# A change to a kernel

A Trainium2 kernel in Tile. Each change is traced through the code before it is run; then its result is given, and at the end why.

## The inputs

From the reference program:

~~~python
kernel_name = 'mk_xattn_ffn_d1_seqx_r2_5da952'
~~~

The reference program's inputs, by name, type and shape:

~~~text
x: float32 [16, 512, 512]
ctx_2048: float32 [16, 512, 1024]
mask_BxS2_if0: int32 [16, 512]
L0_xattn_W_in: float32 [512, 512]
L0_xattn_b_in: float32 [512]
L0_xattn_g_res: float32 [512]
L0_xattn_g_init: float32 [1024]
L0_ffn_W_r: float32 [512, 512]
L0_ffn_W_k: float32 [512, 512]
L0_ffn_W_v: float32 [512, 512]
L0_ffn_mu_r: float32 [512]
L0_ffn_mu_k: float32 [512]
~~~

## The kernel

This version passes the check below.

~~~python
import math
from contextlib import ExitStack
import numpy as np
import concourse.bass as bass
import concourse.tile as tile
from concourse import mybir
from concourse._compat import with_exitstack
F32 = mybir.dt.float32
F32R = mybir.dt.float32r
F16 = mybir.dt.float16
BF16 = mybir.dt.bfloat16
I32 = mybir.dt.int32
AF = mybir.ActivationFunctionType
ALU = mybir.AluOpType
AX = mybir.AxisListType
PSUM = bass.MemoryType.PSUM
DRAM = bass.MemoryType.DRAM
P = 128
T = 512
D = 512
DG = 1024
NJ = 4
NC = 4
EPSILON = 0.001
BCOEF = float(np.exp(np.float32(-EPSILON)))
ADEC = -math.expm1(-EPSILON)
@with_exitstack
def block_kernel(
    ctx: ExitStack,
    tc: tile.TileContext,
    x: bass.AP,
    xT: bass.AP,
    cx: bass.AP,
    mask: bass.AP,
    winT: bass.AP,
    brow: bass.AP,
    ginit: bass.AP,
    wrT: bass.AP,
    wkT: bass.AP,
    wvT: bass.AP,
    cols_d: bass.AP,
    consts_d: bass.AP,
    tri_d: bass.AP,
    out: bass.AP,
):
    nc = tc.nc
    NB = x.shape[0]
    cpool = ctx.enter_context(tc.tile_pool(name="cpool", bufs=1))
    wpool = ctx.enter_context(tc.tile_pool(name="wpool", bufs=1))
    xpool = ctx.enter_context(tc.tile_pool(name="xpool", bufs=3))
    rpool = ctx.enter_context(tc.tile_pool(name="rpool", bufs=2))
    apool = ctx.enter_context(tc.tile_pool(name="apool", bufs=4))
    gpool = ctx.enter_context(tc.tile_pool(name="gpool", bufs=5))
    hpool = ctx.enter_context(tc.tile_pool(name="hpool", bufs=4))
    tpool = ctx.enter_context(tc.tile_pool(name="tpool", bufs=2))
    spool = ctx.enter_context(tc.tile_pool(name="spool", bufs=3))
    dpool = ctx.enter_context(tc.tile_pool(name="dpool", bufs=3, space=DRAM))
    ps_mm = ctx.enter_context(tc.tile_pool(name="ps_mm", bufs=3, space=PSUM))
    ps_tr = ctx.enter_context(tc.tile_pool(name="ps_tr", bufs=4, space=PSUM))
    ps_c = ctx.enter_context(tc.tile_pool(name="ps_c", bufs=1, space=PSUM))
    x_of, raw_of, xh_of, mv_of, rs_of, s_of, cx_of, sq_of = ({} for _ in range(8))
    pc_of, pa_of, pk_of, pr_of, pw_of, tr_of, pm_of = ({} for _ in range(7))
    r2_of, y_of, pv_of, m_of, kr_of, ka_of, sg_of = ({} for _ in range(7))
    def load_raw(b):
        raw_of[b] = []
        for h in range(2):
            t = rpool.tile([P, 2, T], F32, tag="raw", name=f"raw{b}_{h}")
            nc.sync.dma_start(
                t, xT[b].rearrange("(p cc) t -> p cc t", cc=NC)[:, 2 * h : 2 * h + 2]
            )
            raw_of[b].append(t)
    def load_x(b):
        t = xpool.tile([P, NJ, D], F32, tag="x", name=f"x{b}")
        nc.sync.dma_start(t, x[b].rearrange("(p j) d -> p j d", j=NJ))
        x_of[b] = t
    def load_ctx(b, j):
        t = gpool.tile([P, DG], F32, tag="cx", name=f"cx{b}_{j}")
        nc.sync.dma_start(t, cx[b].rearrange("(p j) d -> p j d", j=NJ)[:, j])
        cx_of[(b, j)] = t
    tri = cpool.tile([P, P], F16, name="tri")
    ones = cpool.tile([P, P], F16, name="ones")
    consts = cpool.tile([P, 3, P], F32, name="consts")
    iota, scan_m, ident = consts[:, 0], consts[:, 1], consts[:, 2]
    b_bc = cpool.tile([P, D], F32, name="b_bc")
    g_bc = cpool.tile([P, D], F32, name="g_bc")
    cols = cpool.tile([P, 3, NC], F32, name="cols")
    g_c, mu = cols[:, 0], cols[:, 1:3]
    om = cpool.tile([P, 2, NC], F32, name="om")
    msk = cpool.tile([P, NC, NB], I32, name="msk")
    mhalf = cpool.tile([P, NJ], F32, name="mhalf")
    plug = cpool.tile([P, NB, NJ], I32, name="plug")
    wh, wl, wstage = {}, {}, {}
    def load_w(nm, src, tag):
        wstage[nm] = []
        for h in range(2):
            t = hpool.tile([P, 2, D], F32, tag=tag, name=f"ws{nm}{h}")
            for g in range(2):
                nc.sync.dma_start(t[:, g], src[:, 2 * h + g])
            wstage[nm] += [t[:, 0], t[:, 1]]
        wh[nm] = wpool.tile([P, NC, D], F32R, name=f"wh{nm}")
        wl[nm] = wpool.tile([P, NC, D], F32R, name=f"wl{nm}")
    def split_w(nm, c, eng):
        src = wstage[nm][c]
        nc.scalar.copy(wh[nm][:, c], src)
        eng.tensor_tensor(wl[nm][:, c], src, wh[nm][:, c].bitcast(F32), ALU.subtract)
    def prep_wa_mean():
        gm = tpool.tile([P, NC, P], F32, tag="pv", name="gm")
        nc.vector.tensor_scalar(
            gm, g_c.unsqueeze(2).broadcast_to([P, NC, P]), 1.0 / D, None, ALU.mult
        )
        pm = ps_mm.tile([P, D], F32, tag="mm", name="pm")
        for c in range(NC):
            nc.tensor.matmul(
                pm, gm[:, c], wstage["a"][c], start=(c == 0), stop=(c == NC - 1)
            )
        pm_of["a"] = pm
    def prep_wa(c):
        w = wstage["a"][c]
        nc.vector.scalar_tensor_tensor(
            w, w, g_c[:, c : c + 1], pm_of["a"], ALU.mult, ALU.subtract
        )
        split_w("a", c, nc.vector)
    hj = cpool.tile([P, 2, NC, NB], F32, name="hj")
    ohj = cpool.tile([P, NC, NB, NJ], F16, name="ohj")
    lh_of = []
    def limbs():
        lm = tpool.tile([P, NC, 3, NB], I32, tag="pv", name="lm")
        nc.vector.tensor_scalar(lm[:, :, 0], msk, 2047, None, ALU.bitwise_and)
        nc.vector.tensor_scalar(
            lm[:, :, 1], msk, 11, 2047, ALU.arith_shift_right, ALU.bitwise_and
        )
        nc.vector.tensor_scalar(lm[:, :, 2], msk, 22, None, ALU.arith_shift_right)
        lh = tpool.tile([P, NC, 3, NB], F16, tag="kr", name="lh")
        nc.vector.tensor_copy(lh, lm)
        lh_of.append(lh)
    def boundaries():
        lh = lh_of.pop()
        pc = ps_tr.tile([P, NC, 3, NB], F32, tag="tr", name="pcum")
        for c in range(NC):
            for k in range(c + 1):
                nc.tensor.matmul(
                    pc[:, c], tri if k == c else ones, lh[:, k], start=(k == 0), stop=(k == c)
                )
        cum = tpool.tile([P, 3, NC, NB], I32, tag="kr", name="cum")
        for w in range(3):
            nc.vector.tensor_copy(cum[:, w], pc[:, :, w])
        for w, sh in ((1, 11), (2, 22)):
            nc.vector.tensor_scalar(cum[:, w], cum[:, w], sh, None, ALU.logical_shift_left)
        neg = tpool.tile([P, NC, NB], I32, tag="sg", name="neg")
        v = cum[:, 0]
        nc.vector.memset(neg, -1)
        for t in (cum[:, 1], cum[:, 2], msk, neg):
            nc.gpsimd.tensor_tensor(v, v, t, ALU.add)
        nc.vector.tensor_scalar(neg, v, 31, T, ALU.arith_shift_right, ALU.bitwise_and)
        nc.gpsimd.tensor_tensor(v, v, neg, ALU.add)
        nc.vector.tensor_scalar(cum[:, 1], v, 2, None, ALU.arith_shift_right)
        nc.vector.tensor_scalar(cum[:, 2], v, 3, None, ALU.bitwise_and)
        nc.vector.tensor_copy(hj, cum[:, 1:3])
        nc.vector.tensor_tensor(
            ohj,
            hj[:, 1].unsqueeze(3).broadcast_to([P, NC, NB, NJ]),
            iota[:, 0:NJ].unsqueeze(1).unsqueeze(1).broadcast_to([P, NC, NB, NJ]),
            ALU.is_equal,
        )
    def make_plug(b0, n):
        cp = ps_c.tile([P, n * (NJ + 1)], F32, tag="c", name=f"cp{b0}")
        cnt = cp[:, : n * NJ].rearrange("p (b j) -> p b j", j=NJ)
        pb = cp[:, n * NJ :]
        for b in range(b0, b0 + n):
            ohp = tpool.tile([P, NC, P], F16, tag="pv", name=f"ohp{b}")
            nc.vector.tensor_tensor(
                ohp,
                hj[:, 0, :, b].unsqueeze(2).broadcast_to([P, NC, P]),
                iota.unsqueeze(1).broadcast_to([P, NC, P]),
                ALU.is_equal,
            )
            for c in range(NC):
                nc.tensor.matmul(
                    cnt[:, b - b0], ohp[:, c], ohj[:, c, b], start=(c == 0), stop=(c == NC - 1)
                )
        bm = spool.tile([P, n, NJ], F16, tag="bm", name=f"bm{b0}", bufs=1)
        nc.vector.tensor_scalar(bm, cnt, 1.0, None, ALU.min)
        for j in range(1, NJ):
            nc.vector.tensor_tensor(bm[:, :, j], bm[:, :, j], bm[:, :, j - 1], ALU.add)
        nc.tensor.matmul(pb, tri, bm[:, :, NJ - 1], start=True, stop=True)
        pf = spool.tile([P, n, NJ], F32, tag="pf", name=f"pf{b0}", bufs=1)
        nc.vector.tensor_tensor(pf, bm, pb.unsqueeze(2).broadcast_to([P, n, NJ]), ALU.add)
        nc.vector.tensor_scalar(pf, pf, -1.0, 0.0, ALU.add, ALU.max)
        nc.vector.tensor_copy(plug[:, b0 : b0 + n], pf)
    def x_hi(b, c, tag="xh"):
        pool = apool if tag == "xh" else hpool
        t = pool.tile([P, 2, T], F32R, tag=tag, name=f"xh{b}_{c}")
        nc.scalar.copy(t[:, 0], raw_of[b][c // 2][:, c % 2])
        xh_of[b, c] = t
    def x_lo(b, c, eng):
        t = xh_of[b, c]
        eng.tensor_tensor(
            t[:, 1], raw_of[b][c // 2][:, c % 2], t[:, 0].bitcast(F32), ALU.subtract
        )
    def stat1(b, j):
        if j == 0:
            mv_of[b] = (
                spool.tile([P, NJ, 6], F32, tag="st", name=f"st{b}"),
                spool.tile([P, NJ, 2], F32, tag="mv", name=f"mv{b}"),
            )
        st, mv = mv_of[b]
        nc.vector.bn_stats(st[:, j], x_of[b][:, j])
        nc.vector.bn_aggr(mv[:, j], st[:, j])
    def stat1_end(b):
        _, mv = mv_of.pop(b)
        rs = spool.tile([P, NJ], F32, tag="rs", name=f"rs{b}")
        nc.vector.tensor_scalar(rs, mv[:, :, 1], 1.0 + 1e-5, 1e-10, ALU.mult, ALU.add)
        nc.gpsimd.tensor_tensor(rs, rs, mhalf, ALU.pow)
        rs_of[b] = rs
        nc.gpsimd.dma_start(
            x_of[b], b_bc.unsqueeze(1).broadcast_to([P, NJ, D]), accum_op=ALU.add
        )
    def sq(b, j):
        if j == 0:
            sq_of[b] = spool.tile([P, NJ], F32, tag="sq", name=f"sq{b}")
        jk = tpool.tile([P, DG], BF16, tag="junk", name=f"jk{b}_{j}", bufs=1)
        nc.scalar.activation(jk, cx_of[b, j], AF.Square, accum_out=sq_of[b][:, j : j + 1])
    def sq_end(b):
        nc.vector.tensor_scalar(sq_of[b], sq_of[b], 1.0 / DG, 1e-5, ALU.mult, ALU.add)
        nc.gpsimd.tensor_tensor(sq_of[b], sq_of[b], mhalf, ALU.pow)
    def scan_u(b, j):
        u = cx_of[b, j][:, :D]
        nc.vector.scalar_tensor_tensor(
            u, u, sq_of[b][:, j : j + 1], g_bc, ALU.mult, ALU.mult
        )
        if j:
            nc.vector.scalar_tensor_tensor(
                u, cx_of[b, j - 1][:, :D], ADEC, u, ALU.mult, ALU.add
            )
    def scan_mm(b):
        pc = ps_c.tile([P, D], F32, tag="c", name=f"pc{b}")
        nc.tensor.matmul(pc, scan_m, cx_of[b, NJ - 1][:, :D], start=True, stop=True)
        pc_of[b] = pc
        s_of[b] = dpool.tile([T, D], F32, tag="dr", name=f"dr{b}")
    def scan_s(b, j):
        u = cx_of[b, j][:, :D]
        nc.vector.scalar_tensor_tensor(u, pc_of[b], ADEC ** (j + 1), u, ALU.mult, ALU.add)
        nc.sync.dma_start(s_of[b].rearrange("(p j) d -> p j d", j=NJ)[:, j], u)
    def mm3(ps, lh, rh):
        n = 0
        for q, w in ((0, 0), (1, 0), (0, 1)):
            for c in range(NC):
                nc.tensor.matmul(
                    ps, lh(c, q, w), rh(c, q, w), start=(n == 0), stop=(n == 3 * NC - 1)
                )
                n += 1
    W2 = lambda nm, w: (wh, wl)[w][nm]
    def a_mm(b, j, pool=None):
        pool, tag = pool or (ps_mm, "mm")
        ps = pool.tile([P, D], F32, tag=tag, name=f"pa{b}_{j}")
        sl = slice(j * P, (j + 1) * P)
        mm3(ps, lambda c, q, w: xh_of[b, c][:, q, sl], lambda c, q, w: W2("a", w)[:, c])
        pa_of[b, j] = ps
    def a_end(b, j):
        xt = x_of[b][:, j]
        nc.vector.scalar_tensor_tensor(
            xt, pa_of.pop((b, j)), rs_of[b][:, j : j + 1], xt, ALU.mult, ALU.add
        )
    def gather(b, j):
        nc.gpsimd.indirect_dma_start(
            out=x_of[b][:, j],
            out_offset=None,
            in_=s_of[b],
            in_offset=bass.IndirectOffsetOnAxis(ap=plug[:, b, j : j + 1], axis=0),
            compute_op=ALU.add,
        )
    def stat2(b, j):
        st = spool.tile([P, 6], F32, tag="st2", name=f"st2{b}_{j}", bufs=4)
        mv = spool.tile([P, 2], F32, tag="mv2", name=f"mv2{b}_{j}", bufs=4)
        r = spool.tile([P, 2], F32, tag="r2", name=f"r2{b}_{j}", bufs=4)
        nc.vector.bn_stats(st, x_of[b][:, j])
        nc.vector.bn_aggr(mv, st)
        nc.vector.tensor_scalar(r[:, 0:1], mv[:, 1:2], 1e-5, None, ALU.add)
        nc.gpsimd.tensor_tensor(r[:, 0:1], r[:, 0:1], mhalf[:, 0:1], ALU.pow)
        r2_of[b, j] = (mv, r)
    def norm2(b, j):
        mv, r = r2_of.pop((b, j))
        nc.vector.scalar_tensor_tensor(
            r[:, 1:2], mv[:, 0:1], -1.0, r[:, 0:1], ALU.mult, ALU.mult
        )
        y = tpool.tile([P, D], F32, tag="y", name=f"y{b}_{j}")
        nc.scalar.activation(
            y, x_of[b][:, j], AF.Identity, scale=r[:, 0:1], bias=r[:, 1:2]
        )
        y_of[b, j] = y
    def transp(b, j):
        if j == 0:
            tr_of[b] = [
                ps_tr.tile([P, T], F32, tag="tr", name=f"tr{b}_{c}") for c in range(NC)
            ]
        y = y_of.pop((b, j))
        for c in range(NC):
            nc.tensor.transpose(
                tr_of[b][c][:, j * P : (j + 1) * P], y[:, c * P : (c + 1) * P], ident
            )
    def mix_prev(b, w, c):
        pt, o = tr_of[b][c], om[:, w, c : c + 1]
        pv = tpool.tile([P, T], F32, tag="pv", name=f"pv{b}_{w}_{c}")
        nc.vector.memset(pv[:, 0:1], 0.0)
        nc.scalar.activation(pv[:, P:], pt[:, : T - P], AF.Copy, scale=o)
        nc.scalar.activation(pv[:, 1:P], pt[:, T - P : T - 1], AF.Copy, scale=o)
        pv_of[b, w, c] = pv
    def mix(b, w, c):
        pv = pv_of[b, w, c]
        nc.vector.scalar_tensor_tensor(
            pv, tr_of[b][c], mu[:, w, c : c + 1], pv, ALU.mult, ALU.add
        )
        t = hpool.tile([P, 2, T], F32R, tag=f"m{w}", name=f"m{b}_{w}_{c}")
        nc.scalar.copy(t[:, 0], pv)
        m_of[b, w, c] = t
    def mix_lo(b, w, c):
        t = m_of[b, w, c]
        nc.vector.tensor_tensor(
            t[:, 1], pv_of.pop((b, w, c)), t[:, 0].bitcast(F32), ALU.subtract
        )
    def k_mm(b, d):
        ps = ps_mm.tile([P, T], F32, tag="mm", name=f"pk{b}_{d}")
        sl = slice(d * P, (d + 1) * P)
        mm3(ps, lambda c, q, w: W2("k", w)[:, c, sl], lambda c, q, w: m_of[b, 1, c][:, q])
        pk_of[b, d] = ps
    def k_relu(b, d):
        kr = tpool.tile([P, T], F32, tag="kr", name=f"kr{b}_{d}")
        nc.scalar.activation(kr, pk_of[b, d], AF.Relu)
        kr_of[b, d] = kr
    def k_sq(b, d):
        kr = kr_of[b, d]
        nc.vector.scalar_tensor_tensor(kr, pk_of.pop((b, d)), 0.0, kr, ALU.max, ALU.mult)
        t = hpool.tile([P, 2, T], F32R, tag="ka", name=f"ka{b}_{d}")
        nc.scalar.copy(t[:, 0], kr)
        ka_of[b, d] = t
    def k_lo(b, d, eng):
        t = ka_of[b, d]
        eng.tensor_tensor(t[:, 1], kr_of.pop((b, d)), t[:, 0].bitcast(F32), ALU.subtract)
    def r_mm(b, j):
        ps = ps_mm.tile([P, D], F32, tag="mm", name=f"pr{b}_{j}")
        sl = slice(j * P, (j + 1) * P)
        mm3(ps, lambda c, q, w: m_of[b, 0, c][:, q, sl], lambda c, q, w: W2("r", w)[:, c])
        pr_of[b, j] = ps
    def r_sig(b, j):
        sg = tpool.tile([P, D], F32, tag="sg", name=f"sg{b}_{j}")
        nc.scalar.activation(sg, pr_of.pop((b, j)), AF.Sigmoid)
        sg_of[b, j] = sg
    def v_mm(b, j):
        ps = ps_mm.tile([P, D], F32, tag="mm", name=f"pw{b}_{j}")
        sl = slice(j * P, (j + 1) * P)
        mm3(ps, lambda c, q, w: ka_of[b, c][:, q, sl], lambda c, q, w: W2("v", w)[:, c])
        pw_of[b, j] = ps
    def v_end(b, j):
        sg = sg_of.pop((b, j))
        nc.vector.tensor_tensor(sg, pw_of.pop((b, j)), sg, ALU.mult)
        nc.gpsimd.tensor_tensor(x_of[b][:, j], x_of[b][:, j], sg, ALU.add)
    def store(b, j0, j1):
        nc.sync.dma_start(
            out[b].rearrange("(p j) d -> p j d", j=NJ)[:, j0:j1], x_of[b][:, j0:j1]
        )
    DVE, POOL = nc.vector, nc.gpsimd
    nc.vector.memset(mhalf, -0.5)
    nc.vector.memset(ones, 1.0)
    warm = spool.tile([P, NJ], F32, tag="sq", name="warm")
    nc.scalar.activation(warm, mhalf, AF.Sigmoid)
    wsrc = {
        "a": winT.rearrange("(p cc) e -> p cc e", cc=NC),
        "k": wkT.rearrange("(cc p) e -> p cc e", p=P),
        "r": wrT.rearrange("(cc p) e -> p cc e", p=P),
        "v": wvT.rearrange("(cc p) e -> p cc e", p=P),
    }
    NA = min(3, NB)
    nc.scalar.dma_start(cols, cols_d)
    load_w("a", wsrc["a"], "ka")
    nc.scalar.dma_start(msk, mask)
    nc.scalar.dma_start(tri, tri_d)
    load_raw(0)
    for j in range(NJ):
        load_ctx(0, j)
    nc.scalar.dma_start(consts, consts_d)
    nc.scalar.dma_start(g_bc, ginit[0:D].partition_broadcast(P))
    load_x(0)
    nc.scalar.dma_start(b_bc, brow.partition_broadcast(P))
    if NA > 1:
        load_raw(1)
        load_x(1)
    load_w("k", wsrc["k"], "ka")
    if NA > 2:
        load_x(2)
    limbs()
    prep_wa_mean()
    x_hi(0, 0)
    x_hi(0, 1)
    x_lo(0, 0, POOL)
    x_lo(0, 1, POOL)
    for c in range(NC):
        prep_wa(c)
        if c < 2:
            x_hi(0, c + 2)
            x_lo(0, c + 2, POOL)
    for j in range(NJ):
        a_mm(0, j, (ps_tr, "tr"))
    boundaries()
    make_plug(0, 1)
    nc.vector.tensor_scalar(om, mu, -1.0, 1.0, ALU.mult, ALU.add)
    nc.vector.tensor_scalar(g_bc, g_bc, BCOEF, None, ALU.mult)
    for j in range(NJ):
        sq(0, j)
    sq_end(0)
    for j in range(NJ):
        scan_u(0, j)
    scan_mm(0)
    if NA > 1:
        for c in range(NC):
            x_hi(1, c, "m1")
            x_lo(1, c, POOL)
    for j in range(NJ):
        stat1(0, j)
    stat1_end(0)
    for j in range(NJ):
        scan_s(0, j)
    if NA > 2:
        load_raw(2)
    load_w("r", wsrc["r"], "ka")
    if NA > 1:
        for j in range(NJ):
            a_mm(1, j)
            if j == 1:
                for q in range(NJ):
                    a_end(0, q)
                    gather(0, q)
            if j == 2:
                for q in range(NJ):
                    stat1(1, q)
                stat1_end(1)
                a_end(1, 0)
                a_end(1, 1)
        for j in (2, 3):
            a_end(1, j)
    else:
        for q in range(NJ):
            a_end(0, q)
            gather(0, q)
    if NA > 2:
        for c in range(NC):
            x_hi(2, c)
            x_lo(2, c, POOL)
    for c in range(NC):
        split_w("k", c, POOL)
    for j in range(NJ):
        stat2(0, j)
    for j in range(NJ):
        norm2(0, j)
        transp(0, j)
        if NA > 2:
            a_mm(2, j)
            if j == 0:
                for q in range(NJ):
                    stat1(2, q)
                stat1_end(2)
            else:
                a_end(2, j - 1)
    load_w("v", wsrc["v"], "ka")
    for j in range(NJ):
        if NB > 1:
            load_ctx(1, j)
    if NB > 3:
        load_raw(3)
    mix_prev(0, 1, 0)
    for c in range(NC):
        mix(0, 1, c)
        if c + 1 < NC:
            mix_prev(0, 1, c + 1)
        mix_lo(0, 1, c)
    if NA > 2:
        a_end(2, 3)
    for nm in "rv":
        for c in range(NC):
            split_w(nm, c, POOL)
    if NB > 1:
        make_plug(1, NB - 1)
    for i in range(NB):
        n1, n2, n3 = i + 1 < NB, i + 2 < NB, i + 3 < NB
        xa = n1 and i >= 2
        ka_eng = POOL if i < 2 else DVE
        for s in range(16):
            if s < 4:
                k_mm(i, s)
            elif s < 8:
                if xa:
                    a_mm(i + 1, s - 4)
            elif s % 2 == 0:
                r_mm(i, (s - 8) // 2)
            else:
                v_mm(i, (s - 8) // 2)
            if s == 0:
                if i:
                    v_end(i - 1, 3)
                    store(i - 1, 2, 4)
                    if n2:
                        load_x(i + 2)
                mix_prev(i, 0, 0)
                mix(i, 0, 0)
                mix_lo(i, 0, 0)
            if 1 <= s <= 4:
                k_relu(i, s - 1)
                if s < 4:
                    mix_prev(i, 0, s)
                k_sq(i, s - 1)
                if s < 4:
                    mix(i, 0, s)
                k_lo(i, s - 1, ka_eng)
                if s < 4:
                    mix_lo(i, 0, s)
            if n1 and i < 2:
                b = i + 1
                if s == 0:
                    for j in range(NJ):
                        sq(b, j)
                    sq_end(b)
                if 1 <= s <= 4:
                    scan_u(b, s - 1)
                if s == 4:
                    scan_mm(b)
                    for j in range(NJ):
                        scan_s(b, j)
                        if i + 2 < NB:
                            load_ctx(i + 2, j)
                    for j in range(NJ):
                        gather(b, j)
            if n2 and i:
                b = i + 2
                d = 8 if i == 1 else 0
                if d <= s < d + 4:
                    sq(b, s - d)
                    if s == d + 3:
                        sq_end(b)
                d = 11 if i == 1 else 4
                if d <= s < d + 4:
                    scan_u(b, s - d)
                    if s == d + 3:
                        scan_mm(b)
                if i == 1 and s == 15:
                    for j in range(NJ):
                        scan_s(b, j)
                        if n3:
                            load_ctx(i + 3, j)
                if i > 1 and 8 <= s < 12:
                    scan_s(b, s - 8)
                    if n3:
                        load_ctx(i + 3, s - 8)
            if xa and 5 <= s <= 8:
                a_end(i + 1, s - 5)
                gather(i + 1, s - 5)
            if n1 and 7 <= s <= 10:
                stat2(i + 1, s - 7)
            if n1 and 8 <= s <= 11:
                norm2(i + 1, s - 8)
                if s % 2:
                    transp(i + 1, s - 9)
                    transp(i + 1, s - 8)
            if n2 and i and 9 <= s <= 12:
                x_hi(i + 2, s - 9)
                x_lo(i + 2, s - 9, DVE)
                if s == 12 and n3:
                    load_raw(i + 3)
            if s >= 9:
                if s % 2:
                    r_sig(i, (s - 9) // 2)
                else:
                    v_end(i, (s - 10) // 2)
            if s == 13:
                store(i, 0, 2)
            if n1 and 12 <= s <= 15:
                mix_prev(i + 1, 1, s - 12)
                mix(i + 1, 1, s - 12)
                mix_lo(i + 1, 1, s - 12)
            if i and n2 and s >= 12:
                stat1(i + 2, s - 12)
                if s == 15:
                    stat1_end(i + 2)
    v_end(NB - 1, 3)
    store(NB - 1, 2, 4)
def prepare(inputs):
    A = {k: np.asarray(v) for k, v in inputs.items()}
    x = A["x"]
    NB = x.shape[0]
    c32 = np.ascontiguousarray
    q = np.arange(P)
    dlt = q[None, :] - q[:, None] - 1
    with np.errstate(under="ignore"):
        sc = np.where(dlt >= 0, np.exp(math.log(ADEC) * 4.0 * np.maximum(dlt, 0)), 0.0)
    return {
        "x": c32(x),
        "xT": c32(x.reshape(NB, P, NJ, D).transpose(0, 3, 2, 1)).reshape(NB, D, T),
        "cx": c32(A["ctx_2048"]),
        "mask": c32(A["mask_BxS2_if0"].reshape(NB, NC, P).transpose(2, 1, 0)),
        "winT": c32(A["L0_xattn_W_in"].T),
        "brow": c32(A["L0_xattn_b_in"]),
        "ginit": c32(A["L0_xattn_g_init"]),
        "wrT": c32(A["L0_ffn_W_r"].T),
        "wkT": c32(A["L0_ffn_W_k"].T),
        "wvT": c32(A["L0_ffn_W_v"].T),
        "cols_d": c32(
            np.stack(
                [
                    A["L0_xattn_g_res"].reshape(P, NC),
                    A["L0_ffn_mu_r"].reshape(NC, P).T,
                    A["L0_ffn_mu_k"].reshape(NC, P).T,
                ],
                axis=1,
            )
        ),
        "consts_d": np.stack(
            [np.tile(q.astype(np.float32), (P, 1)), sc.astype(np.float32), np.eye(P, dtype=np.float32)],
            axis=1,
        ),
        "tri_d": (q[:, None] < q[None, :]).astype(np.float16),
    }
def kernel(**inputs):
    import concourse.bacc as bacc
    from concourse.bass_utils import run_bass_kernel_spmd
    arrays = prepare(inputs)
    nc = bacc.Bacc("TRN2", target_bir_lowering=False, num_devices=1)
    args = {
        k: nc.dram_tensor(k, v.shape, mybir.dt.from_np(v.dtype), kind="ExternalInput").ap()
        for k, v in arrays.items()
    }
    o = nc.dram_tensor("out", arrays["x"].shape, F32, kind="ExternalOutput").ap()
    with tile.TileContext(nc) as tc:
        block_kernel(tc, **args, out=o)
    r = run_bass_kernel_spmd(nc, [arrays], core_ids=[0])
    return r.results[0]["out"]
~~~

## The check

Each version is built for the chip and then run in the instruction-level simulator with its race detector on. The run must end, and the outputs must be finite and agree with the reference within bounds. A version can fail by a data race, a semaphore race, a deadlock, NaN or inf, wrong values, a read of memory that it has not written, or a refusal by the build. The simulator fills memory that was never written with NaN and refuses most reads of bytes that still belong to an earlier tile. Tile gives a tile its slot at its first write; tiles of one tag take their slots in the order in which the code first writes them, while other ready work may be reordered; a deadlock over slots is found when the kernel is built.

## Change 1, to the kernel above

~~~diff
--- before.py
+++ after.py
@@ -16,6 +16,7 @@
 PSUM = bass.MemoryType.PSUM
 DRAM = bass.MemoryType.DRAM
 P = 128
+ENGINES = ("tensor", "vector", "scalar", "gpsimd", "sync")
 T = 512
 D = 512
 DG = 1024
@@ -24,6 +25,18 @@
 EPSILON = 0.001
 BCOEF = float(np.exp(np.float32(-EPSILON)))
 ADEC = -math.expm1(-EPSILON)
+class InOrder:
+    def __init__(self, tc):
+        for name in ENGINES:
+            setattr(self, name, InOrderEngine(tc, getattr(tc.nc, name)))
+class InOrderEngine:
+    def __init__(self, tc, engine):
+        self._tc, self._engine = tc, engine
+    def __getattr__(self, name):
+        op = getattr(self._engine, name)
+        def issue(*args, **kwargs):
+            return self._tc.keep_in_program_order(op(*args, **kwargs))
+        return issue
 @with_exitstack
 def block_kernel(
     ctx: ExitStack,
@@ -43,7 +56,7 @@
     tri_d: bass.AP,
     out: bass.AP,
 ):
-    nc = tc.nc
+    nc = InOrder(tc)
     NB = x.shape[0]
     cpool = ctx.enter_context(tc.tile_pool(name="cpool", bufs=1))
     wpool = ctx.enter_context(tc.tile_pool(name="wpool", bufs=1))
@@ -99,10 +112,12 @@
             wstage[nm] += [t[:, 0], t[:, 1]]
         wh[nm] = wpool.tile([P, NC, D], F32R, name=f"wh{nm}")
         wl[nm] = wpool.tile([P, NC, D], F32R, name=f"wl{nm}")
-    def split_w(nm, c, eng):
-        src = wstage[nm][c]
-        nc.scalar.copy(wh[nm][:, c], src)
-        eng.tensor_tensor(wl[nm][:, c], src, wh[nm][:, c].bitcast(F32), ALU.subtract)
+    def hi_w(nm, c):
+        nc.scalar.copy(wh[nm][:, c], wstage[nm][c])
+    def lo_w(nm, c, eng):
+        eng.tensor_tensor(
+            wl[nm][:, c], wstage[nm][c], wh[nm][:, c].bitcast(F32), ALU.subtract
+        )
     def prep_wa_mean():
         gm = tpool.tile([P, NC, P], F32, tag="pv", name="gm")
         nc.vector.tensor_scalar(
@@ -119,7 +134,7 @@
         nc.vector.scalar_tensor_tensor(
             w, w, g_c[:, c : c + 1], pm_of["a"], ALU.mult, ALU.subtract
         )
-        split_w("a", c, nc.vector)
+        hi_w("a", c)
     hj = cpool.tile([P, 2, NC, NB], F32, name="hj")
     ohj = cpool.tile([P, NC, NB, NJ], F16, name="ohj")
     lh_of = []
@@ -135,7 +150,7 @@
         lh_of.append(lh)
     def boundaries():
         lh = lh_of.pop()
-        pc = ps_tr.tile([P, NC, 3, NB], F32, tag="tr", name="pcum")
+        pc = ps_c.tile([P, NC, 3, NB], F32, tag="c", name="pcum")
         for c in range(NC):
             for k in range(c + 1):
                 nc.tensor.matmul(
@@ -206,15 +221,18 @@
         st, mv = mv_of[b]
         nc.vector.bn_stats(st[:, j], x_of[b][:, j])
         nc.vector.bn_aggr(mv[:, j], st[:, j])
-    def stat1_end(b):
+    def stat1_end(b, dma=True):
         _, mv = mv_of.pop(b)
         rs = spool.tile([P, NJ], F32, tag="rs", name=f"rs{b}")
         nc.vector.tensor_scalar(rs, mv[:, :, 1], 1.0 + 1e-5, 1e-10, ALU.mult, ALU.add)
         nc.gpsimd.tensor_tensor(rs, rs, mhalf, ALU.pow)
         rs_of[b] = rs
-        nc.gpsimd.dma_start(
-            x_of[b], b_bc.unsqueeze(1).broadcast_to([P, NJ, D]), accum_op=ALU.add
-        )
+        if dma:
+            nc.gpsimd.dma_start(
+                x_of[b], b_bc.unsqueeze(1).broadcast_to([P, NJ, D]), accum_op=ALU.add
+            )
+    def add_b(b, j, eng):
+        eng.tensor_tensor(x_of[b][:, j], x_of[b][:, j], b_bc, ALU.add)
     def sq(b, j):
         if j == 0:
             sq_of[b] = spool.tile([P, NJ], F32, tag="sq", name=f"sq{b}")
@@ -370,12 +388,14 @@
         "v": wvT.rearrange("(cc p) e -> p cc e", p=P),
     }
     NA = min(3, NB)
+    J = range(NJ)
+    MM, TR = (ps_mm, "mm"), (ps_tr, "tr")
     nc.scalar.dma_start(cols, cols_d)
     load_w("a", wsrc["a"], "ka")
     nc.scalar.dma_start(msk, mask)
     nc.scalar.dma_start(tri, tri_d)
     load_raw(0)
-    for j in range(NJ):
+    for j in J:
         load_ctx(0, j)
     nc.scalar.dma_start(consts, consts_d)
     nc.scalar.dma_start(g_bc, ginit[0:D].partition_broadcast(P))
@@ -386,86 +406,85 @@
         load_x(1)
     load_w("k", wsrc["k"], "ka")
     if NA > 2:
-        load_x(2)
+        load_raw(2)
+    nc.vector.tensor_scalar(om, mu, -1.0, 1.0, ALU.mult, ALU.add)
     limbs()
     prep_wa_mean()
-    x_hi(0, 0)
-    x_hi(0, 1)
-    x_lo(0, 0, POOL)
-    x_lo(0, 1, POOL)
+    boundaries()
+    make_plug(0, 1)
+    for c in range(NC):
+        x_hi(0, c)
+        x_lo(0, c, POOL)
+    nc.vector.tensor_scalar(g_bc, g_bc, BCOEF, None, ALU.mult)
     for c in range(NC):
         prep_wa(c)
-        if c < 2:
-            x_hi(0, c + 2)
-            x_lo(0, c + 2, POOL)
-    for j in range(NJ):
-        a_mm(0, j, (ps_tr, "tr"))
-    boundaries()
-    make_plug(0, 1)
-    nc.vector.tensor_scalar(om, mu, -1.0, 1.0, ALU.mult, ALU.add)
-    nc.vector.tensor_scalar(g_bc, g_bc, BCOEF, None, ALU.mult)
-    for j in range(NJ):
-        sq(0, j)
+        if c:
+            lo_w("a", c - 1, DVE)
+        if c % 2:
+            sq(0, c // 2)
+    lo_w("a", 3, DVE)
+    a_mm(0, 0, MM)
+    sq(0, 2)
+    sq(0, 3)
     sq_end(0)
-    for j in range(NJ):
+    a_mm(0, 1, MM)
+    a_mm(0, 2, MM)
+    for j in J:
         scan_u(0, j)
-    scan_mm(0)
+    a_mm(0, 3, TR)
     if NA > 1:
         for c in range(NC):
             x_hi(1, c, "m1")
             x_lo(1, c, POOL)
-    for j in range(NJ):
+    for j in J:
         stat1(0, j)
-    stat1_end(0)
-    for j in range(NJ):
+    scan_mm(0)
+    stat1_end(0, dma=False)
+    for j in J:
+        add_b(0, j, POOL)
+    for j in J:
         scan_s(0, j)
+    if NA > 1:
+        a_mm(1, 0, TR)
+    for j in J:
+        a_end(0, j)
     if NA > 2:
-        load_raw(2)
+        load_x(2)
     load_w("r", wsrc["r"], "ka")
+    for c in range(NC):
+        hi_w("k", c)
     if NA > 1:
-        for j in range(NJ):
-            a_mm(1, j)
-            if j == 1:
-                for q in range(NJ):
-                    a_end(0, q)
-                    gather(0, q)
-            if j == 2:
-                for q in range(NJ):
-                    stat1(1, q)
-                stat1_end(1)
-                a_end(1, 0)
-                a_end(1, 1)
-        for j in (2, 3):
-            a_end(1, j)
-    else:
-        for q in range(NJ):
-            a_end(0, q)
-            gather(0, q)
+        for j in J:
+            stat1(1, j)
+        stat1_end(1, dma=False)
+        a_mm(1, 1, TR)
+        a_mm(1, 2, TR)
+        a_mm(1, 3, MM)
+    for j in J:
+        gather(0, j)
     if NA > 2:
         for c in range(NC):
             x_hi(2, c)
-            x_lo(2, c, POOL)
-    for c in range(NC):
-        split_w("k", c, POOL)
-    for j in range(NJ):
+            x_lo(2, c, DVE)
+        a_mm(2, 0)
+        a_mm(2, 1)
+    for j in J:
+        if NA > 1:
+            add_b(1, j, POOL)
+            a_end(1, j)
         stat2(0, j)
-    for j in range(NJ):
-        norm2(0, j)
-        transp(0, j)
-        if NA > 2:
-            a_mm(2, j)
-            if j == 0:
-                for q in range(NJ):
-                    stat1(2, q)
-                stat1_end(2)
-            else:
-                a_end(2, j - 1)
-    load_w("v", wsrc["v"], "ka")
-    for j in range(NJ):
-        if NB > 1:
-            load_ctx(1, j)
-    if NB > 3:
-        load_raw(3)
+        if j:
+            norm2(0, j - 1)
+            transp(0, j - 1)
+    norm2(0, 3)
+    transp(0, 3)
+    if NA > 2:
+        a_mm(2, 2)
+        for j in J:
+            stat1(2, j)
+        stat1_end(2, dma=False)
+        for j in J:
+            add_b(2, j, POOL)
     mix_prev(0, 1, 0)
     for c in range(NC):
         mix(0, 1, c)
@@ -473,10 +492,23 @@
             mix_prev(0, 1, c + 1)
         mix_lo(0, 1, c)
     if NA > 2:
-        a_end(2, 3)
+        a_end(2, 0)
+        a_mm(2, 3)
+    for c in range(NC):
+        lo_w("k", c, POOL)
+    load_w("v", wsrc["v"], "ka")
+    if NB > 3:
+        load_raw(3)
+    if NB > 1:
+        for j in J:
+            load_ctx(1, j)
+    if NA > 2:
+        for j in J[1:]:
+            a_end(2, j)
     for nm in "rv":
         for c in range(NC):
-            split_w(nm, c, POOL)
+            hi_w(nm, c)
+            lo_w(nm, c, POOL)
     if NB > 1:
         make_plug(1, NB - 1)
     for i in range(NB):
~~~

### Trace

1. The diff in order.
 - `ENGINES`, `InOrder` and `InOrderEngine` pass every engine call's result to `tc.keep_in_program_order`.
 - `nc = InOrder(tc)`.
 - `split_w` becomes `hi_w` (scalar) and `lo_w`, writing `wh` and `wl` from `wstage`.
 - `pcum` moves from `ps_tr` "tr" to `ps_c` "c" (bufs=1).
 - `stat1_end` gains `dma`, and `add_b` adds `b_bc` to `x_of[b][:, j]`.
 - `J`, `MM` and `TR` are new names.
 - `load_raw(2)` takes the early place of `load_x(2)`, which moves after `scan_s(0)`. `om`, `boundaries` and `make_plug(0, 1)` move up.
 - The prologue for batches 0 to 2 is reordered over tags mm(3), tr(4), c(1), ka(4), m1(4), xh(4), raw(2) and cx(5).
 - The main loop's text is unchanged, but its calls now run through the wrapper.

2. The wrapper. Every `nc.` use in the body is `nc.<engine>.<op>(...)` on tensor, vector, scalar, gpsimd or sync, and all five are set. `DVE, POOL = nc.vector, nc.gpsimd` are wrappers too, so `eng.tensor_tensor` is covered. Pools come from `tc`. The body of `keep_in_program_order` is not shown. It is read as an order per engine; that part stays open. Under it, the question is whether any queue waits on a release that stands behind it.

3. raw, two slots, on the sync queue. `load_raw(0)` fills both. `load_raw(1)` waits for `x_lo(0, c)`, which needs scalar copies and POOL work fed only by `load_raw(0)` and the earlier `load_w("a")`. `load_raw(2)` waits for `x_lo(1, c)`. Does anything before `x_lo(1)` need a sync DMA behind `load_raw(2)`? POOL first runs the adds of `boundaries`, `x_lo(0)` and the `sq_end(0)` power. Those use msk (scalar queue), raw0 and cx0, all issued ahead. The `scan_s(0)` stores stand behind but feed only the gathers. No cycle.

4. Tag c, one slot. The order is pcum, cp0, pc0, cp1. pcum ends at the three `tensor_copy(cum[:, w], ...)` on vector, issued before anything that needs cp0. cp0 ends at `pf`, and pc0 at `scan_s(0, 3)`. Each release precedes the next writer. pcum needs 4*3*NB*4 = 48*NB bytes of one bank, as before, and its groups run one after another, so a later `first_mm` clears only the bits of finished groups (the Trainium skill, PSUM page: bits, not data).

5. Tag mm, three slots. The order is pm, pa0_0, pa0_1, pa0_2, pa1_3, pa2_0, pa2_1, pa2_2, pa2_3.
 - pa0_2 takes pm's slot after `prep_wa(3)`.
 - pa1_3, pa2_0 and pa2_1 take those of pa0_0 to pa0_2 after `a_end(0, 0..2)`, issued earlier on vector.
 - pa2_2 needs `a_end(1, 3)`, in trip j=3 before it.
 - pa2_3 needs `a_end(2, 0)`, on the line above it.

 Closed.

6. Tag tr, four slots: pa0_3, pa1_0, pa1_1, pa1_2, then tr0_0 to tr0_3. `transp(0, 0)` is issued in trip j=1, when only `a_end(0, 3)`, `a_end(1, 0)` and `a_end(1, 1)` have been issued. Its fourth transpose writes tr0_3, whose slot holds pa1_2 until `a_end(1, 2)` in trip j=2. Is that a deadlock? PE stops there. Vector goes on to `a_end(1, 2)`, which needs `add_b(1, 2)` on POOL, rs1, and `a_mm(1, 2)`, already ahead on PE. Ahead of it on vector are `stat2(0, 1)`, which waits for a gather, and the `r[:, 1:2]` write of `norm2(0, 0)`, which waits for POOL's power. Ahead of `add_b(1, 2)` on POOL are powers that wait for vector only. None waits for the stopped transpose, so the slot comes free. y has two slots: `norm2(0, 2)` waits for `transp(0, 0)`, and `a_end(1, 2)` and `a_end(1, 3)` are already ahead of it. Tight but acyclic.

7. Tag ka: a, k, r, v, two tiles each. r reuses a's slots after `lo_w("a", ...)`, all issued earlier. v reuses k's after `lo_w("k", c, POOL)`, on the lines just above `load_w("v")`. ka0_0 needs `lo_w("r")`, issued on POOL before any `k_lo`. m1: xh1_c is last read by `a_mm(1, 3)`, ahead of `mix(0, 1, c)`. xh: xh2_c follows `a_mm(0, 3)`.

8. Values in the split weights. `prep_wa(c)` rewrites `wstage["a"][c]`, `hi_w` copies it, and `lo_w("a", c - 1, DVE)` runs one trip later; trip 3 leaves c=3 to `lo_w("a", 3, DVE)`. All of `wl["a"]` is written before `a_mm(0, 0, MM)`. k: `hi_w` four times, `lo_w` four times, before `k_mm`. r and v are paired.

9. Bias. With `dma=False` the accumulate is skipped for b = 0, 1, 2, and `add_b` runs for j = 0..3 on each: batch 0 after `stat1_end(0)`, batch 1 before each `a_end(1, j)`, batch 2 after `stat1_end(2)`. The `bn_stats` reads precede the adds, so the statistics exclude the bias as before. Batches 3 and up keep the DMA. The operands of `add_b` are float32 in SBUF, which GpSimd may access. Each `gather(0, j)` follows `a_end(0, j)` on the same bytes, so Tile tracks that pair.

10. First reads. `om` reads `mu` after the `cols` DMA is issued. `boundaries` uses tri, ones, msk and iota, all issued earlier. `scan_u` uses `g_bc` after its scaling. `plug[:, 0]` is written before `gather(0)`. `stat1(2)` reads x2 after the later `load_x(2)`, which precedes it. `J[1:]` is a valid range slice.

11. The main loop with queues in order.
 - mm: k_mm 3 needs `k_sq(i, 0)` at s=1; r_mm 2 at s=12 needs `v_end(i, 0)` at s=10; the next `k_mm(i, 2)` needs `v_end(i - 1, 3)` at s=0.
 - tr: `transp(i + 1)` at s=9 needs `mix(i, 0, 3)` at s=3.
 - cx: `load_ctx(i + 2, 1)` waits for the store of `scan_s(b, 0)`, ahead on sync.
 - x: `load_x(i + 2)` follows `store(i - 1, 2, 4)`.
 - pv: each third tile follows a `mix_lo`.
 - raw: `load_raw(i + 3)` at s=12 follows the last `x_lo`.

 Every release precedes the demand.

12. Forecast. The riskiest access is the first write to tr0_3 by `transp(0, 0)`. It is closed by `a_end(1, j)` in trip j=2, which vector reaches without PE. What remains is the unseen body of `keep_in_program_order`. No fault follows from the printed lines, so a pass is expected.

Verdict before the run: it passes the check (chance of passing: 77 in 100).

### Result

The version passed the check.

## Why change 1 passed

A near version deadlocked:

~~~text
DeadlockException: Deadlock detected!
Tile pcum_242 (needed by I-243, InstMatmult from kernel.py::38) is waiting for a slot of tag 'tr' of pool 'ps_tr' (bufs=4); all of that tag's slots are held by pa0_0_190, pa0_1_203, pa0_2_216, pa0_3_229.
If the tiles on a line above must be live at the same time, raise bufs= for their tag or give some of them another tag.
  line 643, in kernel: with tile.TileContext(nc) as tc:
~~~

From that version to this one (the hunks that bear on the fault; 7 others are left out):

~~~diff
--- before.py
+++ after.py
@@ -149,5 +151,5 @@
     def boundaries():
         lh = lh_of.pop()
-        pc = ps_tr.tile([P, NC, 3, NB], F32, tag="tr", name="pcum")
+        pc = ps_c.tile([P, NC, 3, NB], F32, tag="c", name="pcum")
         for c in range(NC):
             for k in range(c + 1):
@@ -400,84 +407,83 @@
     load_w("k", wsrc["k"], "ka")
     if NA > 2:
-        load_x(2)
+        load_raw(2)
+    nc.vector.tensor_scalar(om, mu, -1.0, 1.0, ALU.mult, ALU.add)
     limbs()
     prep_wa_mean()
-    x_hi(0, 0)
-    x_hi(0, 1)
-    x_lo(0, 0, POOL)
-    x_lo(0, 1, POOL)
+    boundaries()
+    make_plug(0, 1)
+    for c in range(NC):
+        x_hi(0, c)
+        x_lo(0, c, POOL)
+    nc.vector.tensor_scalar(g_bc, g_bc, BCOEF, None, ALU.mult)
     for c in range(NC):
         prep_wa(c)
-        if c < 2:
-            x_hi(0, c + 2)
-            x_lo(0, c + 2, POOL)
-    for j in range(NJ):
-        a_mm(0, j, (ps_tr, "tr"))
-    boundaries()
-    make_plug(0, 1)
-    nc.vector.tensor_scalar(om, mu, -1.0, 1.0, ALU.mult, ALU.add)
-    nc.vector.tensor_scalar(g_bc, g_bc, BCOEF, None, ALU.mult)
-    for j in range(NJ):
-        sq(0, j)
+        if c:
+            lo_w("a", c - 1, DVE)
+        if c % 2:
+            sq(0, c // 2)
+    lo_w("a", 3, DVE)
+    a_mm(0, 0, MM)
+    sq(0, 2)
+    sq(0, 3)
     sq_end(0)
-    for j in range(NJ):
+    a_mm(0, 1, MM)
+    a_mm(0, 2, MM)
+    for j in J:
         scan_u(0, j)
-    scan_mm(0)
+    a_mm(0, 3, TR)
     if NA > 1:
         for c in range(NC):
             x_hi(1, c, "m1")
             x_lo(1, c, POOL)
-    for j in range(NJ):
+    for j in J:
         stat1(0, j)
-    stat1_end(0)
-    for j in range(NJ):
+    scan_mm(0)
+    stat1_end(0, dma=False)
+    for j in J:
+        add_b(0, j, POOL)
+    for j in J:
         scan_s(0, j)
+    if NA > 1:
+        a_mm(1, 0, TR)
+    for j in J:
+        a_end(0, j)
     if NA > 2:
-        load_raw(2)
+        load_x(2)
     load_w("r", wsrc["r"], "ka")
+    for c in range(NC):
+        hi_w("k", c)
     if NA > 1:
-        for j in range(NJ):
-            a_mm(1, j)
-            if j == 1:
-                for q in range(NJ):
-                    a_end(0, q)
-                    gather(0, q)
-            if j == 2:
-                for q in range(NJ):
-                    stat1(1, q)
-                stat1_end(1)
-                a_end(1, 0)
-                a_end(1, 1)
-        for j in (2, 3):
-            a_end(1, j)
-    else:
-        for q in range(NJ):
-            a_end(0, q)
-            gather(0, q)
+        for j in J:
+            stat1(1, j)
+        stat1_end(1, dma=False)
+        a_mm(1, 1, TR)
+        a_mm(1, 2, TR)
+        a_mm(1, 3, MM)
+    for j in J:
+        gather(0, j)
     if NA > 2:
         for c in range(NC):
             x_hi(2, c)
-            x_lo(2, c, POOL)
-    for c in range(NC):
-        split_w("k", c, POOL)
-    for j in range(NJ):
+            x_lo(2, c, DVE)
+        a_mm(2, 0)
+        a_mm(2, 1)
+    for j in J:
+        if NA > 1:
+            add_b(1, j, POOL)
+            a_end(1, j)
         stat2(0, j)
-    for j in range(NJ):
-        norm2(0, j)
-        transp(0, j)
-        if NA > 2:
-            a_mm(2, j)
-            if j == 0:
-                for q in range(NJ):
-                    stat1(2, q)
-                stat1_end(2)
-            else:
-                a_end(2, j - 1)
-    load_w("v", wsrc["v"], "ka")
-    for j in range(NJ):
-        if NB > 1:
-            load_ctx(1, j)
-    if NB > 3:
-        load_raw(3)
+        if j:
+            norm2(0, j - 1)
+            transp(0, j - 1)
+    norm2(0, 3)
+    transp(0, 3)
+    if NA > 2:
+        a_mm(2, 2)
+        for j in J:
+            stat1(2, j)
+        stat1_end(2, dma=False)
+        for j in J:
+            add_b(2, j, POOL)
     mix_prev(0, 1, 0)
     for c in range(NC):
~~~

The most exposed place is `boundaries()` with each engine held to program order. `pcum` now comes from `ps_c.tile([P, NC, 3, NB], F32, tag="c", name="pcum")`, and `boundaries()` is called before any `a_mm`. Tag c has one slot, and each holder's last reader (the `cum` copies, `pf`, `scan_s(0, 3)`) stands ahead of the next holder's work.

The near version drew `pcum` from `ps_tr` after four `a_mm(0, j, (ps_tr, "tr"))`. The message names exactly that: `pcum_242` waits while `pa0_0_190` to `pa0_3_229` hold all four slots. Only `a_end(0, q)` on vector frees them, and it stands behind the copies `cum[:, w], pc[:, :, w]`, which read `pcum`. The first matmul into `pcum` thus waits for a vector instruction queued behind one that needs that matmul. The message gives the slots and holders; the vector half is read from the code.

The same lines stand in the starting kernel, without the wrapper. Ready work may be reordered there, and `a_end(0, q)` needs nothing from `boundaries()`, so it could likely run first. No printed hunk of the near diff touches the wrapper. By the hunk headers its old side has `def boundaries()` at line 149, 13 lines below line 136 of the starting kernel, and 13 is the number of lines that the wrapper adds; so both its sides carry the wrapper.

The other tight place is tr0_3, which reuses pa1_2's slot. `a_end(1, 2)` frees it, and nothing ahead of that on vector waits for a transpose.

On a chip. No chip run of this version is shown, and a pass in the simulator leaves that open.

The trace in hindsight. Steps 4 and 6 carry the pass: step 4 shows tag c draining in order, step 6 shows the stopped `transp(0, 0)` being freed by `a_end(1, 2)`.

Step 6 has one false list: "Ahead of `add_b(1, 2)` on POOL are powers that wait for vector only". The four `gather(0, j)` calls are also ahead on gpsimd; they need the `scan_s` stores on sync. Those stores do not wait for the transpose, so the conclusion stands.

Step 3 says that the work before `x_lo(0, c)` is fed only by `load_raw(0)` and `load_w("a")`. The adds of `boundaries` are ahead of it on gpsimd and also need the msk and tri loads; those are on the scalar queue and issued earlier, so no cycle follows.

Step 4 notes the move of `pcum` but does not say that tag tr closes a cycle when `boundaries()` follows the four `a_mm(0, j, (ps_tr, "tr"))`, as in the near version. The slot counts of steps 5, 7 and 11 recount correctly. Step 2 left the unprinted body of `keep_in_program_order` open; the pass settles that this build accepts it.

To carry over. When a kernel's engines are put into program order, check for each slot wait that the instruction releasing the slot does not stand, on its own engine, behind one that needs the waiting write; reordering may have hidden this before.
